# A change to a kernel

A Trainium2 kernel in raw Bass for eight cores. Each change is traced through the code before it is run; then its result is given, and at the end why.

## The inputs

From the reference program:

~~~python
kernel_name = 'mk_seq_postln_d1_jaxref_1024_450b25'
~~~

The reference program's inputs, by name, type and shape, before any split over the cores:

~~~text
L0_attn_input_tensor: float32 [8, 4096, 1024]
L0_attn_ln_gamma: float32 [1024]
L0_attn_ln_beta: float32 [1024]
L0_attn_W_in: float32 [1024, 4232]
L0_attn_b_in: float32 [4232]
L0_attn_A_log: float32 [8]
L0_attn_D_skip: float32 [8]
L0_attn_dt_bias: float32 [8]
L0_attn_W_out: float32 [2048, 1024]
L0_attn_b_out: float32 [1024]
L0_ffn_U1: float32 [1024, 256]
L0_ffn_V1: float32 [256, 4096]
L0_ffn_b1: float32 [4096]
L0_ffn_U2: float32 [4096, 256]
L0_ffn_V2: float32 [256, 1024]
L0_ffn_b2: float32 [1024]
~~~

## The kernel

This version passes the check below. Parts that the changes do not touch are left out, as marked.

~~~python
import numpy as np
from contextlib import ExitStack
import concourse.bass as bass
import concourse.mybir as mybir
from concourse.bass import AP
from concourse.bass_utils import run_bass_kernel_spmd
F32 = mybir.dt.float32
I32 = mybir.dt.int32
AF = mybir.ActivationFunctionType
ALU = mybir.AluOpType
D = 1024
SEQ = 4096
HEADS = 8
T = 512
NT = SEQ // T
NC = 4
EPS = 1e-5
RING = 6
WZ, WX, WO, WU2, WU1, WV1, WV2, WP = 0, 16, 32, 48, 56, 58, 66, 68
TZ, TX, TO = WZ, WX, WO
TP = 48
PAIR = {1: 4, 2: 5, 3: 3, 4: 0, 5: 1, 6: 6, 7: 2}
RAW = {1: 0, 2: 2, 6: 3}
COMB = {4: 0, 5: 1, 7: 2, 3: 3}
def build_nc():
    nc = bass.Bass("TRN2", target_bir_lowering=False)
    ctx = ExitStack()
    def din(name, shape):
        return nc.dram_tensor(name, shape, F32, kind="ExternalInput")
    dx = din("x", [SEQ, D])
    dxf = din("xf", [8, 128, SEQ])
    dw = din("wst", [84, 128, 1024])
    dwbc = din("wbc", [128, 8, 128])
    dwdt = din("wdt", [128, 8, 8])
    dbz = din("bz", [128, 16])
    dbx = din("bx", [1, 2048])
# ... lines 37 to 50 left out
    dout = nc.dram_tensor("out", [SEQ, D], F32, kind="ExternalOutput")
    dscr = nc.dram_tensor("scr", [2, 8, T], F32, kind="Internal")
    dwt = nc.dram_tensor("wt", [64, 128, 1024], F32, kind="Internal")
    def sb(name, *shape):
        return ctx.enter_context(nc.sbuf_tensor(name, list(shape), F32))
    uT = [sb("uT0", 128, 8, T), sb("uT1", 128, 8, T)]
    xst = [sb("xst0", 128, 1024), sb("xst1", 128, 1024)]
    r = sb("r", 128, NC, 1024)
    sz = [sb("sz0", 128, 4, T), sb("sz1", 128, 4, T)]
    xs = [sb("xs0", 128, NC, 512), sb("xs1", 128, NC, 512)]
    M = [sb("M0", 128, 2, 2, 384), sb("M1", 128, 2, 2, 384)]
    W = sb("W", 128, 2, 384)
    abc = sb("abc", 128, 2, T)
    S = sb("S", 128, 4608)
    MV = [sb("MV0", 128, T), sb("MV1", 128, T)]
# ... lines 66 to 68 left out
    ring = sb("ring", 128, RING, 1024)
    wbc = sb("wbcS", 128, 8, 128)
    wdt = sb("wdtS", 128, 8, 8)
    PT = sb("PT", 128, 2, T)
    Hs = sb("Hs", 128, 4, T)
# ... lines 74 to 106 left out
    tw = [S[:, i * 2048:(i + 1) * 2048].rearrange("p (a b) -> p a b", a=4) for i in range(2)]
    tw += [uT[1][:, i * 4:(i + 1) * 4, :] for i in range(2)]
    Wf = xst[1]
    Rb, Mb = xst[0][:, 0:512], xst[0][:, 512:1024]
    QT = PT
    PS = ctx.enter_context(nc.psum_tensor("PS", [128, 4096], F32))
    def ps(bank, n=512, off=0, p0=0, pn=128):
        return PS[p0:p0 + pn, bank * 512 + off:bank * 512 + off + n]
    def sem(name):
        return ctx.enter_context(nc.semaphore(name))
    pe_lnb, pe_dt, pe_bc, pe_z, pe_atm, pe_btm, pe_g = (
        sem(n) for n in ("pe_lnb", "pe_dt", "pe_bc", "pe_z", "pe_atm", "pe_btm", "pe_g"))
    pe_t, pe_p, pe_h, pe_q, pe_f, pe_xs, pe_y, pe_hinc, pe_o = (
        sem(n) for n in ("pe_t", "pe_p", "pe_h", "pe_q", "pe_f", "pe_xs", "pe_y", "pe_hinc", "pe_o"))
    pe_zp, pe_xp, pe_op = (sem(n) for n in ("pe_zp", "pe_xp", "pe_op"))
    v_u = sem("v_u")
    v_pro, v_st, v_dg, v_na, v_bc, v_a, v_stk, v_gb = (
        sem(n) for n in ("v_pro", "v_st", "v_dg", "v_na", "v_bc", "v_a", "v_stk", "v_gb"))
    v_x1T, v_e, v_mv, v_m, v_qt, v_xs, v_f, v_out, v_g, v_h, v_o, v_x1 = (
        sem(n) for n in ("v_x1T", "v_e", "v_mv", "v_m", "v_qt", "v_xs", "v_f", "v_out", "v_g", "v_h",
                         "v_o", "v_x1"))
    v_zc, v_xp, v_op, v_s3, v_sy, v_su, v_hp = (
        sem(n) for n in ("v_zc", "v_xp", "v_op", "v_s3", "v_sy", "v_su", "v_hp"))
    s_pro, s_l, s_w, s_z, s_e, s_mv, s_p, s_gelu, s_rm, s_uT, s_zc = (
        sem(n) for n in ("s_pro", "s_l", "s_w", "s_z", "s_e", "s_mv", "s_p", "s_gelu", "s_rm", "s_uT", "s_zc"))
    g_bw, g_b2, g_u, g_tw = (sem(n) for n in ("g_bw", "g_b2", "g_u", "g_tw"))
    d_res, d_out, d_scr, d_r, d_xf, d_abc = (
        sem(n) for n in ("d_res", "d_out", "d_scr", "d_r", "d_xf", "d_abc"))
    d_xst = [sem("d_xst%d" % i) for i in range(2)]
    d_tl, d_ts = ([sem("%s%d" % (n, i)) for i in range(4)] for n in ("d_tl", "d_ts"))
    d_w = [sem("d_w%d" % i) for i in range(RING)]
    d_late, d_xf0 = sem("d_late"), sem("d_xf0")
    d_row = [sem("d_row%d" % i) for i in range(NC)]
    n_res, n_late = 12, 6
    d_ts_all = [16 * (6 + 4)] * 4
    def zbase(j, q):
        return 28 * (j - 1) + 7 * q
    def xbase(j, g):
        return 14 * (j - 1) + 7 * g
    def z_weights(j, q, ns):
        return [((dw, WZ + 4 * q + RAW[n]) if n in RAW else (dwt, TZ + 4 * q + COMB[n]), pe_zp, zbase(j, q) + n)
                for n in ns]
    def o_weights(j, q, ns):
        return [((dw, WO + 4 * q + RAW[n]) if n in RAW else (dwt, TO + 4 * q + COMB[n]), pe_op, zbase(j, q) + n)
                for n in ns]
    def x_weights(j, g, ns):
        out = []
        for n in ns:
            for h in range(2):
                if n in RAW:
                    place = (dw, WX + 8 * g + 4 * h + RAW[n])
                else:
                    place = (dwt, TX + 8 * g + 4 * h + COMB[n])
                out.append((place, pe_xp, xbase(j, g) + n))
        return out
    first, rest = (1, 2, 3, 4), (5, 6, 7)
    stream = []
# ... lines 164 to 170 left out
    n_first = len(stream)
    for j in range(1, NT + 1):
        if j < NT:
            stream += z_weights(j, 0, first + rest)
        stream += [((dw, WU1 + i), pe_p, 2 * j) for i in range(2)]
# ... lines 176 to 180 left out
        stream += [((None, 15), pe_q, 16 * j)]
        if j < NT:
            stream += x_weights(j, 0, (1,))
        stream += [((dw, WV2 + i), pe_f, 4 * j) for i in range(2)]
        if j < NT:
            stream += x_weights(j, 0, first[1:] + rest) + z_weights(j, 1, first + rest)
            stream += o_weights(j, 0, first + rest) + z_weights(j, 2, first + rest)
# ... lines 188 to 194 left out
    def sync_program(e):
        for dst, src in (
            (ident[:], dident.ap()), (ones[:], dones.ap()), (gam[:], dgam.ap()), (bet[:], dbet.ap()),
            (wdt[:], dwdt.ap()), (wbc[:], dwbc.ap()), (bdt[:], dbdt.ap()), (dtb[:], ddtb.ap()),
            (Acol[:], dalog.ap()), (bBs[:], dbB.ap()), (bCs[64:128], dbC.ap()), (bz[:], dbz.ap()),
        ):
            e.dma_start(out=dst, in_=src).then_inc(d_res, 16)
        for n, ((tensor, place), _, _) in enumerate(stream):
# ... lines 203 to 217 left out
                            in_=AP(dwt, (TP + place) * 131072, [[1024, 128], [1, 512]])).then_inc(d_w[n % RING], 16)
                e.dma_start(out=ring[:, n % RING, 512:896],
                            in_=AP(dw, (WP + place) * 131072, [[1024, 128], [1, 384]])).then_inc(d_w[n % RING], 16)
                continue
            e.dma_start(out=ring[:, n % RING], in_=AP(tensor, place * 131072, [[1024, 128], [1, 1024]])).then_inc(
                d_w[n % RING], 16)
        e.wait_ge(d_out, 16 * NC * NT)
    def tensor_program(e):
        taken = 0
        def slot():
            nonlocal taken
            n = taken
            taken += 1
            e.wait_ge(d_w[n % RING], landed[n])
            return ring[:, n % RING]
        def ln_broadcast(j):
            e.wait_ge(v_dg, j + 1)
            if j == 1:
                e.wait_ge(v_h, 2)
            elif j:
                e.wait_ge(v_f, 4 * (j - 1))
            e.matmul(ps(6), ones[:, 0:128], Wf[:, 0:512], start=True, stop=True)
            e.matmul(ps(7), ones[:, 0:128], Wf[:, 512:1024], start=True, stop=True).then_inc(pe_lnb, 1)
        def dt_and_bc(j):
            e.wait_ge(s_uT, 8 * j + 8)
            if j:
                e.wait_ge(v_h, 8 * j)
            for k in range(8):
                mm = e.matmul(ps(6, p0=32 * (k % 4), pn=8), wdt[:, k, :], uT[j % 2][:, k, :], start=(k < 4), stop=(k >= 4))
            mm.then_inc(pe_dt, 1)
            for k in range(8):
                mm = e.matmul(ps(7), wbc[:, k, :], uT[j % 2][:, k, :], start=(k == 0), stop=(k == 7))
            mm.then_inc(pe_bc, 1)
        def z_group(q):
            for i in range(4):
                n = 4 * q + i
                if i % 2 == 0:
                    w = [slot(), slot()]
                if i >= 2 or q == 1:
                    e.wait_ge(s_z, n - 1)
                elif q >= 2:
                    e.wait_ge(v_o, 4 * (q - 2) + 3)
                for k in range(8):
                    o = (k % 4) * 256 + (i % 2) * 128
                    mm = e.matmul(ps(i % 2), w[k // 4][:, o:o + 128], uT[0][:, k, :], start=(k == 0), stop=(k == 7))
                mm.then_inc(pe_z, 1)
        def operand(n, a, combined, k, half):
            if n in (1, 2):
                return a[:, k + half * (n - 1), 0:256]
            if n in (5, 7):
                return a[:, k + (half if n == 7 else 0), 256:512]
            return combined[{4: 0, 3: 1, 6: 2}[n]][:, k, :]
        def z_product(j, q, n):
            a, x = ((0, 2) if q == 3 else (2, 0))
            bank = a if n in (1, 3, 5, 7) else x
            sc, vc = 16 * (j - 1) + 4 * q, 12 * (j - 1) + 3 * q
            if n == 3 and q == 0:
                e.wait_ge(v_su, j)
            if n == 5 and q == 0:
                e.wait_ge(v_s3, j)
            if n >= 3:
                done, count = {3: (s_zc, sc + 1), 4: (v_zc, vc + 1), 5: (s_zc, sc + 2),
                               6: (s_zc, sc + 3), 7: (v_zc, vc + 2)}[n]
                e.wait_ge(done, count)
            elif q == 0 and j == 1:
                e.wait_ge(v_o, 16)
            elif q == 0:
# ... lines 285 to 290 left out
            for i in range(2):
                for k in range(4):
                    mm = e.matmul(ps(bank, 256, i * 256), w[:, k * 256 + i * 128:k * 256 + (i + 1) * 128],
                                  operand(n, uT[j % 2], su, k, 4), start=(n in (1, 2, 4) and i == 0 and k == 0),
                                  stop=(k == 3), skip_group_check=True)
            mm.then_inc(pe_zp, 1)
        def x_product(j, g, n):
            bank = 0 if n in (1, 3, 5, 7) else 2
            if n >= 3:
                e.wait_ge(v_xp, xbase(j, g) + n - 2)
            elif g and n == 1:
                e.wait_ge(v_zc, 12 * (j - 1) + 9)
            elif g:
                e.wait_ge(s_zc, 16 * (j - 1) + 12)
            w = [slot(), slot()]
            for i in range(2):
                for k in range(4):
                    mm = e.matmul(ps(bank + i), operand(n, uT[j % 2], su, k, 4)[:, i * 128:(i + 1) * 128],
                                  w[k // 2][:, (k % 2) * 512:(k % 2 + 1) * 512], start=(n in (1, 2, 4) and k == 0),
                                  stop=(k == 3), skip_group_check=True)
            mm.then_inc(pe_xp, 1)
        def o_product(j, q, n):
# ... lines 313 to 331 left out
            for i in range(2):
                for k in range(2):
                    mm = e.matmul(ps(bank + i), operand(n, sz[q % 2], sy, k, 2)[:, i * 128:(i + 1) * 128],
                                  w[:, k * 512:(k + 1) * 512], start=(n in (1, 2, 4) and k == 0),
                                  stop=(k == 1), skip_group_check=True)
            mm.then_inc(pe_op, 1)
# ... lines 338 to 354 left out
        def ffn(j):
            x1T = uT[j % 2]
            e.wait_ge(v_x1, 4 * j + 4)
            for f in range(8):
                if f >= 4:
                    e.wait_ge(v_x1T, 8 * j + f - 3)
                elif f in (0, 2) and j + 1 < NT:
                    done, count = (v_zc, 12 * j + 3) if f == 0 else (s_zc, 16 * j + 4)
                    e.wait_ge(done, count)
# ... lines 364 to 366 left out
            w = [slot(), slot()]
            if j + 1 < NT:
                e.wait_ge(v_gb, j + 2)
            for mt in range(2):
# ... lines 371 to 377 left out
            def hidden(m):
                if m % 4 == 0:
                    w1[m // 4] = slot()
                if m >= 4:
                    e.wait_ge(s_gelu, 32 * j + m - 3)
                for k in range(2):
                    o = (m % 4) * 256 + k * 128
                    mm = e.matmul(ps(m % 4), w1[m // 4][:, o:o + 128], PT[:, k, :], start=(k == 0), stop=(k == 1))
                mm.then_inc(pe_h, 1)
            def second(p):
                w = slot()
                e.wait_ge(v_hp, 16 * j + p + 1)
                for n in (1, 2, 7, 3, 4, 5, 6):
                    o = PAIR[n] * 128
                    mm = e.matmul(ps(4 + (n - 1) // 2, 256, (n - 1) % 2 * 256), w[:, o:o + 128],
                                  operand(n, Hs[:, 2 * (p % 2):2 * (p % 2) + 2], hp[p % 2], 0, 1)
                                  if n in (1, 2, 5, 7) else hp[p % 2][:, {4: 0, 3: 1, 6: 2}[n], :],
                                  start=(p == 0 and n in (1, 3, 5, 7)), stop=(p == 15), skip_group_check=True)
                mm.then_inc(pe_q, 1)
            hidden(0)
# ... lines 398 to 403 left out
        def ffn_out(j):
            w = [slot(), slot()]
            e.wait_ge(v_qt, j + 1)
            for c in range(NC):
                if c >= 2:
                    e.wait_ge(v_f, 4 * j + c - 1)
                for n2 in range(2):
                    for k2 in range(2):
                        mm = e.matmul(ps(4 + 2 * (c % 2) + n2), QT[:, k2, c * 128:(c + 1) * 128],
                                      w[k2][:, n2 * 512:(n2 + 1) * 512], start=(k2 == 0), stop=(k2 == 1))
                mm.then_inc(pe_f, 1)
        def x_group(q):
            w = [slot(), slot(), slot(), slot()]
            for c in range(NC):
                n = 4 * q + c
                if c >= 2 or q == 1:
                    e.wait_ge(v_xs, n - 1)
                elif q >= 2:
                    e.wait_ge(v_o, 4 * (q - 2) + 4)
                for k in range(8):
                    mm = e.matmul(ps(2 + c % 2), uT[0][:, k, c * 128:(c + 1) * 128],
                                  w[k // 2][:, (k % 2) * 512:(k % 2 + 1) * 512], start=(k == 0), stop=(k == 7))
                mm.then_inc(pe_xs, 1)
        def ssm(j, q, b):
            n = 8 * j + 2 * q + b
            X, m, ts = xs[q % 2], M[q % 2], slice(b * 256, (b + 1) * 256)
            if j:
                e.wait_ge(v_xp, xbase(j, q // 2) + ((2, 7) if q % 2 == 0 else (6, 5))[b])
            else:
                e.wait_ge(v_xs, 4 * q + 2 * b + 2)
            e.wait_ge(v_m, n + 1)
            if n % 8:
                e.wait_ge(v_g, n)
            elif j:
                e.wait_ge(v_f, 4 * j)
            else:
                e.wait_ge(v_gb, 1)
            for hh in range(2):
                for pt in range(2):
                    pc = slice(hh * 256 + pt * 128, hh * 256 + (pt + 1) * 128)
                    e.matmul(ps(4 + hh, 256, pt * 256), X[:, 2 * b, pc], m[:, b, hh, 0:256],
                             start=(pt == 0), stop=False, skip_group_check=True)
                    e.matmul(ps(4 + hh, 128, pt * 256 + 128), X[:, 2 * b + 1, pc], m[:, b, hh, 256:384],
                             start=False, stop=False, skip_group_check=True)
            e.wait_ge(v_mv, 4 * j + q + 1)
            if n:
                e.wait_ge(v_h, n)
            for pt in range(2):
                for hh in range(2):
                    hp = slice(hh * 64, (hh + 1) * 64)
                    mm = e.matmul(ps(4 + hh, 256, pt * 256), hS[hp, q, pt * 128:(pt + 1) * 128], MV[q % 2][hp, ts],
                                  start=False, stop=True, skip_group_check=True)
            mm.then_inc(pe_y, 1)
            e.wait_ge(g_bw, 4 * j + q + 1)
            if j + 1 < NT and b == 0 and q == (0 if j else 1):
                e.wait_ge(s_rm, j + 2)
            for s in range(2):
                for hh in range(2):
                    mm = e.matmul(ps(6, 256, 0, hh * 64, 64), Bw[q % 2][:, 2 * b + s, hh, :],
                                  X[:, 2 * b + s, hh * 256:(hh + 1) * 256], start=(s == 0), stop=(s == 1))
            mm.then_inc(pe_hinc, 1)
        def o_group(q):
            w = [slot(), slot(), slot(), slot()]
            for c in range(NC):
                n = 4 * q + c
                e.wait_ge(v_g, 2 * q + c // 2 + 1)
                if c >= 2 or q == 3:
                    e.wait_ge(v_o, n - 1)
                elif c == 0:
                    e.wait_ge(s_z, 4 * (q + 1) + 4)
                else:
                    e.wait_ge(v_xs, 4 * (q + 1) + 4)
                for n2 in range(2):
                    for kk in range(4):
                        o = (kk % 2) * 512
                        mm = e.matmul(ps(2 * (c % 2) + n2), sz[q % 2][:, kk, c * 128:(c + 1) * 128],
                                      w[kk // 2 * 2 + n2][:, o:o + 512], start=(kk == 0), stop=(kk == 3))
                mm.then_inc(pe_o, 1)
        e.wait_ge(d_res, 16 * n_res)
        ln_broadcast(0)
        dt_and_bc(0)
        z_group(0)
        chain(0)
        x_group(0)
        z_group(1)
        ssm(0, 0, 0)
        x_group(1)
        ssm(0, 0, 1)
        o_group(0)
        z_group(2)
        ln_broadcast(1)
        ssm(0, 1, 0)
        x_group(2)
        ssm(0, 1, 1)
        o_group(1)
        z_group(3)
        ssm(0, 2, 0)
        x_group(3)
        ssm(0, 2, 1)
        ssm(0, 3, 0)
        o_group(2)
        ssm(0, 3, 1)
        o_group(3)
        for j in range(1, NT):
            dt_and_bc(j)
            for n in first + rest:
                z_product(j, 0, n)
            chain(j)
            ffn(j - 1)
            x_product(j, 0, 1)
            ffn_out(j - 1)
            x_product(j, 0, 2)
            x_product(j, 0, 3)
            if j + 1 < NT:
                ln_broadcast(j + 1)
            for n in first[3:] + rest:
                x_product(j, 0, n)
# ... lines 521 to 550 left out
            for n in first + rest:
                o_product(j, 3, n)
        ffn(NT - 1)
        ffn_out(NT - 1)
    def vector_program(e):
        e.memset(hS[:], 0.0)
        e.memset(stk[:], 0.0)
        def rsqrt(cs):
            e.drain()
            e.tensor_scalar(nv[:, cs], mv[:, cs, 1], EPS, None, ALU.add)
            e.drain()
            e.tensor_scalar(rs[:, cs].bitcast(I32), nv[:, cs].bitcast(I32), -0.5, float(0x5F3759DF), ALU.mult, ALU.add)
            e.tensor_scalar_mul(nv[:, cs], nv[:, cs], -0.5)
            e.drain()
            for _ in range(3):
                e.tensor_tensor(nt[:, cs], rs[:, cs], rs[:, cs], ALU.mult)
                e.drain()
                e.tensor_tensor(nt[:, cs], nt[:, cs], nv[:, cs], ALU.mult)
                e.drain()
                e.scalar_tensor_tensor(rs[:, cs], nt[:, cs], 1.5, rs[:, cs], ALU.add, ALU.mult)
                e.drain()
        def ln_rows(c, done):
            e.drain()
            for i in range(2):
                for h in range(2):
                    e.bn_stats(bst[:, c + i, h, :], r[:, c + i, h * 512:(h + 1) * 512])
            e.drain()
            for i in range(2):
                e.bn_aggr(mv[:, c + i, :], bst[:, c + i, :, :].rearrange("p a b -> p (a b)"))
            rsqrt(slice(c, c + 2))
            for i in range(c, c + 2):
                e.tensor_scalar(r[:, i, :], r[:, i, :], mv[:, i, 0:1], rs[:, i:i + 1],
                                ALU.subtract, ALU.mult).then_inc(done, 1)
        def row_stats(j, c):
            if j:
                e.wait_ge(d_xst[c % 2], 16 * (2 * (j - 1) + c // 2 + 1))
                rows = xst[c % 2][:]
            else:
                e.wait_ge(d_row[c], 16)
                rows = r[:, c, :]
            for i in range(2):
                st = e.bn_stats(bst[:, c, i, :], rows[:, i * 512:(i + 1) * 512])
            if j:
                st.then_inc(v_st, 1)
        def row_scales(j):
            e.drain()
            for c in range(NC):
                e.bn_aggr(mv[:, c, :], bst[:, c, :, :].rearrange("p a b -> p (a b)"))
            rsqrt(slice(0, NC))
            e.scalar_tensor_tensor(nm[:], mv[:, :, 0], -1.0, rs[:], ALU.mult, ALU.mult)
            e.drain()
        def row_diagonals(j):
            if j == 0:
                e.wait_ge(d_res, 16 * n_res)
            e.drain()
            for c in range(NC):
                e.tensor_scalar_mul(Wf[:, c * 128:(c + 1) * 128], ident[:], rs[:, c:c + 1])
            for c in range(NC):
                dg = e.tensor_scalar_mul(Wf[:, 512 + c * 128:512 + (c + 1) * 128], ident[:], nm[:, c:c + 1])
            dg.then_inc(v_dg, 1)
        def ln1(j):
            for c in range(NC):
                row_stats(j, c)
            row_scales(j)
            row_diagonals(j)
        def steps(j):
            e.wait_ge(pe_dt, j + 1)
            e.drain()
            e.tensor_scalar(dtx, ps(6, pn=8), bdt[:], None, ALU.add)
            e.drain()
            for g in range(1, 4):
                e.tensor_tensor(dtx, ps(6, p0=32 * g, pn=8), dtx, ALU.add)
                e.drain()
            e.scalar_tensor_tensor(dtn, dtx, -1.0, dtx, ALU.mult, ALU.min).then_inc(v_na, 1)
            e.wait_ge(pe_bc, j + 1)
            e.tensor_scalar(BfT[:], ps(7, p0=0, pn=64), bBs[:], None, ALU.add)
            e.tensor_scalar(C2[64:128, :], ps(7, p0=64, pn=64), bCs[64:128], None, ALU.add)
            e.tensor_scalar(C2[0:64, :], ps(7, p0=64, pn=64), bCs[64:128], None, ALU.add).then_inc(v_bc, 1)
            e.wait_ge(s_l, j + 1)
            e.scalar_tensor_tensor(stk[0:8, :], dtx, 0.0, dtl, ALU.max, ALU.add)
            e.drain()
            e.tensor_scalar(dtn, stk[0:8, :], Acol[:], None, ALU.mult)
            e.drain()
            if j:
                e.wait_ge(d_scr, 16 * j)
            for b in range(2):
                bs = slice(b * 256, (b + 1) * 256)
                sc = e.tensor_tensor_scan(aT[:, bs], dtn[:, bs], ones[0:8], 0.0, ALU.add, ALU.mult)
            sc.then_inc(v_a, 1)
            e.drain()
            e.tensor_copy(stk[32:40, :], aT[:])
            if j:
                z_add(j, 0, 2)
                u = uT[j % 2]
                e.tensor_tensor(u[:, 0:4, 256:512], u[:, 0:4, 0:256], u[:, 0:4, 256:512], ALU.subtract).then_inc(v_s3, 1)
            e.wait_ge(s_w, j + 1)
            e.tensor_tensor(stk[64:72, :], wT, stk[0:8, :], ALU.mult).then_inc(v_stk, 1)
        def columns(j):
            if j == 0:
                e.wait_ge(d_late, 16 * n_late)
            e.wait_ge(pe_btm, j + 1)
            if j:
                e.wait_ge(g_bw, 4 * j)
            e.tensor_copy(Btm[:], ps(4, 256).rearrange("p (a b) -> p a b", a=NC))
            e.wait_ge(pe_g, j + 1)
            e.tensor_tensor(Gm[:, 0, :], ps(7, 384), mask[:], ALU.mult)
            e.tensor_tensor(Gm[:, 1, :], ps(5, 384), mask[:], ALU.mult)
            e.wait_ge(pe_atm, j + 1)
            e.tensor_copy(atm[:], ps(6, 384).rearrange("p (a b) -> p a b", a=NC))
            e.drain().then_inc(v_gb, 1)
# ... lines 661 to 693 left out
        def carries(j, q):
            e.wait_ge(s_mv, 4 * j + q + 1)
            e.tensor_copy(el[q % 2][:], MV[q % 2][:, 255:512:256])
            e.drain()
            e.tensor_tensor(MV[q % 2][:], MV[q % 2][:], C2[:], ALU.mult).then_inc(v_mv, 1)
        def all_masks(j, q):
            differences(j, q)
            carries(j, q)
            masks(j, q, 0)
            masks(j, q, 1)
        def xs_out(j, q, c):
            n = 16 * j + 4 * q + c
            e.wait_ge(pe_xs, n + 1)
            if c == 0 and 4 * j + q >= 2:
                e.wait_ge(pe_hinc, 2 * (4 * j + q) - 2)
            e.tensor_tensor(xs[q % 2][:, c, :], ps(2 + c % 2), bxb[:, q * 512:(q + 1) * 512],
                            ALU.add).then_inc(v_xs, 1)
        def gate(j, q, b):
            n = 8 * j + 2 * q + b
            ts = slice(b * 256, (b + 1) * 256)
            e.wait_ge(pe_y, n + 1)
            e.wait_ge(s_z, 16 * j + 4 * q + 4)
            e.tensor_tensor(sz[q % 2][:, :, ts], PS[:, 2048:3072].rearrange("p (a b) -> p a b", a=4),
                            sz[q % 2][:, :, ts], ALU.mult).then_inc(v_g, 1)
            e.wait_ge(pe_hinc, n + 1)
            e.scalar_tensor_tensor(hS[:, q, :], hS[:, q, :], el[q % 2][:, b:b + 1], ps(6, 256),
                                   ALU.mult, ALU.add).then_inc(v_h, 1)
        def z_add(j, q, n):
            z = sz[q % 2]
            e.wait_ge(pe_zp, zbase(j, q) + n)
            e.wait_ge(s_zc, 16 * (j - 1) + 4 * q + {2: 1, 5: 3, 6: 2}[n])
            a, x = ((0, 2) if q == 3 else (2, 0))
            p = ps(a if n == 5 else x).rearrange("p (a b) -> p a b", a=2)
            dst = {2: z[:, 0:2, 0:256], 5: z[:, 2:4, 256:512], 6: z[:, 2:4, 0:256]}[n]
            e.tensor_tensor(dst, p, dst, ALU.add).then_inc(v_zc, 1)
# ... lines 729 to 742 left out
        def o_sum(j, q, n):
            e.wait_ge(pe_op, zbase(j, q) + n)
            a, x = ((0, 2) if q in (0, 3) else (2, 0))
            bank = a if n in (1, 3, 5, 7) else x
            p = PS[:, bank * 512:(bank + 2) * 512].rearrange("p (a b) -> p a b", a=2)
            c = 2 if n in (4, 5, 7) else 0
            d = 0 if n in (1, 2, 7) else 512
            dst = r[:, c:c + 2, d:d + 512]
            e.drain()
            e.tensor_tensor(dst, p, dst, ALU.add).then_inc(v_op, 1)
        def y_parts(j, q):
            z = sz[q % 2]
            a11, a12, a21, a22 = z[:, 0:2, 0:256], z[:, 2:4, 0:256], z[:, 0:2, 256:512], z[:, 2:4, 256:512]
            if 4 * (j - 1) + q:
                e.wait_ge(pe_op, zbase(j, q) - 1)
            e.drain()
            e.tensor_tensor(sy[0], a21, a22, ALU.add)
            e.drain()
            e.tensor_tensor(sy[1], sy[0], a11, ALU.subtract)
            e.tensor_tensor(a21, a11, a21, ALU.subtract)
            e.drain()
            e.tensor_tensor(sy[2], a12, sy[1], ALU.subtract).then_inc(v_sy, 1)
        def scaled(j, i):
            u = uT[j % 2][:, 2 * i:2 * i + 2, :]
            e.tensor_tensor(u, u, Rb.unsqueeze(1).broadcast_to([128, 2, 512]), ALU.mult)
            e.drain()
            e.tensor_tensor(u, u, Mb.unsqueeze(1).broadcast_to([128, 2, 512]), ALU.add).then_inc(v_u, 1)
        def u_part(j, i):
            u = uT[j % 2]
            if i == 0:
                e.wait_ge(s_uT, 8 * j + 8)
                if j == 1:
                    for w in range(2):
# ... lines 776 to 779 left out
            elif i == 1:
                e.drain()
                e.tensor_tensor(su[1], su[0], u[:, 0:4, 0:256], ALU.subtract)
            else:
                e.drain()
                e.tensor_tensor(su[2], u[:, 4:8, 0:256], su[1], ALU.subtract).then_inc(v_su, 1)
        def residual(j):
            if j:
                e.wait_ge(d_r, 16 * j)
            for c in range(NC):
                e.scalar_tensor_tensor(r[:, c, :], r[:, c, :], 2.0, bob[:], ALU.mult, ALU.add)
            e.drain()
        def o_out(j, q, c):
            e.wait_ge(pe_o, 16 * j + 4 * q + c + 1)
            e.tensor_tensor(r[:, c, :], PS[:, 2 * (c % 2) * 512:2 * (c % 2) * 512 + 1024], r[:, c, :],
                            ALU.add).then_inc(v_o, 1)
        def ffn_sum(j, c):
            e.wait_ge(pe_f, 4 * j + c + 1)
            e.wait_ge(g_b2, 4 * j + c + 1)
            b0 = 2048 + 1024 * (c % 2)
            e.drain()
            e.tensor_tensor(r[:, c, :], PS[:, b0:b0 + 1024], r[:, c, :], ALU.add).then_inc(v_f, 1)
        def x1_copies(j):
            for f in range(8):
                e.wait_ge(pe_t, 8 * j + f + 1)
                e.tensor_copy(uT[j % 2][:, f, :], ps(f % 4)).then_inc(v_x1T, 1)
        def hidden_parts(j, p):
            h, o = Hs[:, 2 * (p % 2):2 * (p % 2) + 2], hp[p % 2]
            a11, a12, a21, a22 = h[:, 0, 0:256], h[:, 1, 0:256], h[:, 0, 256:512], h[:, 1, 256:512]
            e.wait_ge(s_gelu, 32 * j + 2 * p + 2)
            if 16 * j + p >= 2:
                e.wait_ge(pe_q, 16 * j + p - 1)
            e.tensor_tensor(o[:, 0], a21, a22, ALU.add)
            e.drain()
            e.tensor_tensor(o[:, 1], o[:, 0], a11, ALU.subtract)
            e.tensor_tensor(a21, a11, a21, ALU.subtract)
            e.drain()
            e.tensor_tensor(o[:, 2], a12, o[:, 1], ALU.subtract).then_inc(v_hp, 1)
        def q_copies(j):
            e.wait_ge(pe_q, 16 * (j + 1))
            def p(n):
                return ps(4 + (n - 1) // 2, 256, (n - 1) % 2 * 256)
            q11, q12, q21, q22 = QT[:, 0, 0:256], QT[:, 1, 0:256], QT[:, 0, 256:512], QT[:, 1, 256:512]
            e.tensor_copy(q11, p(1))
            e.drain()
            e.tensor_tensor(q12, p(3), q11, ALU.add)
            e.drain()
            e.tensor_tensor(q22, p(5), q12, ALU.add)
            e.tensor_tensor(q11, p(2), q11, ALU.add)
            e.drain()
            e.tensor_tensor(q21, p(7), q22, ALU.add)
            e.tensor_tensor(q12, p(4), q12, ALU.add)
            e.drain()
            e.tensor_tensor(q22, p(4), q22, ALU.add)
            e.tensor_tensor(q12, p(6), q12, ALU.add)
            e.drain().then_inc(v_qt, 1)
        ln1(0)
        e.tensor_add(bdt[:], bdt[:], dtb[:])
        e.wait_ge(s_pro, 1)
        e.tensor_scalar_mul(Acol[:], Acol[:], -1.0)
        e.wait_ge(s_rm, 1)
        e.wait_ge(d_xf0, 16)
        for i in range(1, 4):
            scaled(0, i)
        steps(0)
        columns(0)
        all_masks(0, 0)
        for c in range(NC):
            xs_out(0, 0, c)
        gate(0, 0, 0)
        all_masks(0, 1)
        for c in range(NC):
            xs_out(0, 1, c)
        gate(0, 0, 1)
        residual(0)
        for c in range(NC):
            o_out(0, 0, c)
        ln1(1)
        gate(0, 1, 0)
        all_masks(0, 2)
        for c in range(NC):
# ... lines 861 to 866 left out
        all_masks(0, 3)
        e.wait_ge(s_rm, 2)
        e.wait_ge(d_xf, 16)
        for c in range(NC):
            xs_out(0, 3, c)
            scaled(1, c)
        gate(0, 2, 1)
        gate(0, 3, 0)
# ... lines 875 to 881 left out
        for c in range(NC):
            o_out(0, 3, c)
            if c == 1:
                ln_rows(0, v_x1)
        for j in range(1, NT):
            steps(j)
            ln_rows(2, v_x1)
# ... lines 889 to 901 left out
            for i in range(4):
                hidden_parts(j - 1, 4 + i)
                if j + 1 < NT:
                    row_stats(j + 1, i)
            hidden_parts(j - 1, 8)
            if j + 1 < NT:
                row_scales(j + 1)
            hidden_parts(j - 1, 9)
            if j + 1 < NT:
                row_diagonals(j + 1)
            for p in range(10, 16):
# ... lines 913 to 928 left out
            x_sum(j, 0, 6)
            if j + 1 < NT:
                e.wait_ge(s_rm, j + 2)
                e.wait_ge(d_xf, 16 * (j + 1))
                scaled(j + 1, 0)
                scaled(j + 1, 1)
            x_sum(j, 0, 7)
            if j + 1 < NT:
                scaled(j + 1, 2)
                scaled(j + 1, 3)
            gate(j, 0, 0)
            residual(j)
# ... lines 941 to 979 left out
            for n in first:
                o_sum(j, 2, n)
                if n < 4 and j + 1 < NT:
                    u_part(j + 1, n - 1)
            gate(j, 3, 1)
# ... lines 985 to 993 left out
            o_sum(j, 3, 7)
        j = NT - 1
        ln_rows(2, v_x1)
        x1_copies(j)
        for p in range(16):
            hidden_parts(j, p)
        q_copies(j)
        ffn_sum(j, 0)
        ffn_sum(j, 1)
        ln_rows(0, v_out)
        ffn_sum(j, 2)
        ffn_sum(j, 3)
        ln_rows(2, v_out)
    def scalar_program(e):
        def ln_copies(j):
            e.wait_ge(pe_lnb, j + 1)
            e.activation(Rb, ps(6), AF.Identity)
            e.activation(Mb, ps(7), AF.Identity).then_inc(s_rm, 1)
        def affine(j):
            for f in ((2, 3, 0, 4, 5, 1, 6, 7) if j == 0 else range(8)):
                if j == 0 and f < 2:
                    e.wait_ge(g_u, f + 1)
                else:
                    e.wait_ge(v_u, f // 2 if j == 0 else 4 * j + f // 2)
                e.activation(uT[j % 2][:, f, :], uT[j % 2][:, f, :], AF.Identity, scale=gam[:, f:f + 1],
                             bias=bet[:, f:f + 1]).then_inc(s_uT, 1)
        def silu(q):
            for i in range(4):
                ft = 4 * q + i
                e.wait_ge(pe_z, ft + 1)
                e.activation(sz[q % 2][:, i, :], ps(i % 2), AF.Silu, bias=bz[:, ft:ft + 1]).then_inc(s_z, 1)
        def z_put(j, q, n):
            z = sz[q % 2]
            e.wait_ge(pe_zp, zbase(j, q) + n)
            a, x = ((0, 2) if q == 3 else (2, 0))
            p = ps(x if n == 4 else a).rearrange("p (a b) -> p a b", a=2)
            dst = {1: z[:, 0:2, 0:256], 3: z[:, 2:4, 0:256], 4: z[:, 2:4, 256:512], 7: z[:, 0:2, 256:512]}[n]
            e.activation(dst, p, AF.Identity).then_inc(s_zc, 1)
        def z_silu(j, q):
            e.wait_ge(v_zc, 12 * (j - 1) + 3 * q + 3)
            e.drain()
            for i in range(4):
                ft = 4 * q + i
                z = sz[q % 2][:, i, :]
                e.activation(z, z, AF.Silu, bias=bz[:, ft:ft + 1]).then_inc(s_z, 1)
        def exps(j, q):
            n = 4 * j + q
            e.wait_ge(d_abc, 16 * (n + 1))
            if n >= 2:
                e.wait_ge(pe_y, 2 * n - 2)
            for hh in range(2):
                hp = slice(hh * 64, (hh + 1) * 64)
                mvx = e.activation(MV[q % 2][hp, :], abc[hp, hh, :], AF.Exp)
            mvx.then_inc(s_mv, 1)
            e.wait_ge(v_e, n + 1)
            mf = M[q % 2][:].rearrange("p a b c -> p (a b c)")
            e.activation(mf, mf, AF.Exp).then_inc(s_e, 1)
        def softplus(j):
            e.wait_ge(v_na, j + 1)
            e.activation(dtl, dtn, AF.Exp)
            e.drain()
            e.activation(dtl, dtl, AF.Ln, bias=ones[64:72, 0:1]).then_inc(s_l, 1)
        def step_weights(j):
            e.wait_ge(v_a, j + 1)
            for b in range(2):
                bs = slice(b * 256, (b + 1) * 256)
                wx = e.activation(wT[:, bs], aT[:, bs], AF.Exp, scale=-1.0, bias=aT[:, b * 256 + 255:b * 256 + 256])
            wx.then_inc(s_w, 1)
        def hidden(j):
            for mt in range(2):
                e.wait_ge(pe_p, 2 * j + mt + 1)
                e.activation(PT[:, mt, :], ps(4 + mt), AF.Identity).then_inc(s_p, 1)
            for m in range(32):
                n = 32 * j + m
                e.wait_ge(pe_h, n + 1)
                if n >= 4:
                    e.wait_ge(pe_q, n // 2 - 1)
                e.activation(Hs[:, m % 4], ps(m % 4), AF.Gelu_apprx_tanh, bias=b1[:, m:m + 1]).then_inc(s_gelu, 1)
        e.dma_start(out=uT[0][:], in_=AP(dxf, 0, [[SEQ, 128], [128 * SEQ, 8], [1, T]])).then_inc(d_xf0, 16)
        e.wait_ge(d_res, 16 * n_res)
        e.activation(Acol[:], Acol[:], AF.Exp).then_inc(s_pro, 1)
        ln_copies(0)
        affine(0)
        softplus(0)
        step_weights(0)
        silu(0)
        exps(0, 0)
        silu(1)
        exps(0, 1)
        silu(2)
        ln_copies(1)
        exps(0, 2)
        silu(3)
        exps(0, 3)
        affine(1)
        for j in range(1, NT):
            softplus(j)
            z_put(j, 0, 1)
            step_weights(j)
            for n in (3, 4, 7):
                z_put(j, 0, n)
            z_silu(j, 0)
            exps(j, 0)
            hidden(j - 1)
            exps(j, 1)
            if j + 1 < NT:
                ln_copies(j + 1)
            for n in (1, 3, 4, 7):
                z_put(j, 1, n)
            z_silu(j, 1)
            for n in (1, 3, 4, 7):
                z_put(j, 2, n)
            z_silu(j, 2)
            if j + 1 < NT:
                affine(j + 1)
            exps(j, 2)
            exps(j, 3)
            for n in (1, 3, 4, 7):
                z_put(j, 3, n)
            z_silu(j, 3)
        hidden(NT - 1)
    def gpsimd_program(e):
        def load_rows(j, c):
            if c < 2:
                if j > 1:
                    e.wait_ge(v_st, 4 * (j - 2) + c + 3)
                    e.wait_ge(v_u, 4 * (j - 1) + 3)
                else:
                    e.wait_ge(g_u, 2)
                    e.wait_ge(v_u, 3)
                e.wait_ge(pe_lnb, j)
            elif c >= 2:
                e.wait_ge(v_st, 4 * (j - 1) + c - 1)
            e.dma_start(out=xst[c % 2][:], in_=AP(dx, (j * T + c * 128) * D, [[D, 128], [1, D]])).then_inc(
                d_xst[c % 2], 16)
        def load_features(j):
            if j >= 2:
                e.wait_ge(pe_p, 2 * (j - 1))
            else:
                for i in range(2, 4):
                    e.wait_ge(d_ts[i], d_ts_all[i])
            e.dma_start(out=uT[j % 2][:], in_=AP(dxf, j * T, [[SEQ, 128], [128 * SEQ, 8], [1, T]])).then_inc(d_xf, 16)
        def scaled():
            e.wait_ge(s_rm, 1)
            e.wait_ge(d_xf0, 16)
            for f in range(2):
                e.tensor_tensor(uT[0][:, f, :], uT[0][:, f, :], Rb, ALU.mult)
            e.drain()
            for f in range(2):
                e.tensor_tensor(uT[0][:, f, :], uT[0][:, f, :], Mb, ALU.add).then_inc(g_u, 1)
        def spread(j, q):
            n = 4 * j + q
            if n:
                e.wait_ge(v_e, n)
                e.wait_ge(s_mv, n)
            e.dma_start(out=abc[:], in_=AP(dscr, (j % 2) * 8 * T + 2 * q * T, [[0, 128], [T, 2], [1, T]])).then_inc(
                d_abc, 16)
        def weighted_b(j, q):
            n = 4 * j + q
            if q == 0:
                e.wait_ge(v_gb, j + 1)
            if n >= 2:
                e.wait_ge(pe_hinc, 2 * n - 2)
            for c in range(NC):
                for hh in range(2):
                    h = 64 + 2 * q + hh
                    bw = e.tensor_scalar(Bw[q % 2][:, c, hh, :], Btm[:, c, :], atm[:, c, h:h + 1], None, ALU.mult)
            bw.then_inc(g_bw, 1)
        def parts(i):
            place = 4 * (i // 2) * 131072 + i % 2 * 512
            raw = AP(dw, place, [[1024, 128], [131072, 4], [1, 512]])
            if i < 24:
                return raw, [AP(dwt, place, [[1024, 128], [131072, 4], [1, 512]])]
            return raw, [AP(dwt, (TP + 4 * (i - 24)) * 131072 + c * 128, [[1024, 128], [131072, 4], [1, 128]])
                         for c in range(4)]
        def load_part(i):
            if i >= 4:
                e.wait_ge(d_ts[i % 4], 16 * (i // 4))
            e.dma_start(out=tw[i % 4], in_=parts(i)[0]).then_inc(d_tl[i % 4], 16)
        def combine(i):
            t = tw[i % 4]
            if i + 2 < 28:
                load_part(i + 2)
            e.wait_ge(d_tl[i % 4], 16 * (i // 4 + 1))
            e.tensor_tensor(t[:, 0], t[:, 1], t[:, 0], ALU.subtract)
            e.tensor_tensor(t[:, 1], t[:, 3], t[:, 1], ALU.subtract)
            e.drain()
            e.tensor_tensor(t[:, 3], t[:, 3], t[:, 0], ALU.subtract)
            e.drain()
            e.tensor_tensor(t[:, 2], t[:, 2], t[:, 3], ALU.subtract).then_inc(g_tw, 1)
            e.wait_ge(g_tw, i + 1)
            stores = parts(i)[1]
            for c, out in enumerate(stores):
                src = t if len(stores) == 1 else t[:, c].rearrange("p (a b) -> p a b", a=4)
                e.dma_start(out=out, in_=src).then_inc(d_ts[i % 4], 16)
        def spread_first(j):
            e.wait_ge(v_a, j + 1)
            e.dma_start(out=dscr.ap()[j % 2], in_=aT[:]).then_inc(d_scr, 16)
            e.wait_ge(d_scr, 16 * (j + 1))
            spread(j, 0)
        def store(j):
            for c in range(NC):
                e.wait_ge(v_out, 4 * j + c + 1)
                e.dma_start(out=AP(dout, (j * T + c * 128) * D, [[D, 128], [1, D]]), in_=r[:, c, :]).then_inc(d_out, 16)
        def load_residual(j):
            e.wait_ge(d_out, 16 * NC * j)
            e.dma_start(out=r[:], in_=AP(dx, j * T * D, [[D, 128], [128 * D, NC], [1, D]])).then_inc(d_r, 16)
        def add_b2(j):
            e.wait_ge(pe_t, 8 * (j + 1))
            for c in range(NC):
                e.tensor_tensor(r[:, c, :], r[:, c, :], b2b[:], ALU.add).then_inc(g_b2, 1)
        for c in range(NC):
            e.dma_start(out=r[:, c, :], in_=AP(dx, c * 128 * D, [[D, 128], [1, D]])).then_inc(d_row[c], 16)
        scaled()
        load_part(0)
        load_part(1)
        spread_first(0)
        weighted_b(0, 0)
        spread(0, 1)
        load_rows(1, 0)
        load_rows(1, 1)
        weighted_b(0, 1)
        for i in range(0, 8):
            combine(i)
        spread(0, 2)
        for i in range(8, 15):
            combine(i)
        load_rows(1, 2)
        load_rows(1, 3)
        weighted_b(0, 2)
        for i in range(15, 28):
            combine(i)
        load_features(1)
        spread(0, 3)
        weighted_b(0, 3)
        for j in range(1, NT):
            spread_first(j)
            weighted_b(j, 0)
            spread(j, 1)
            add_b2(j - 1)
            if j + 1 < NT:
                load_features(j + 1)
                for c in range(NC):
                    load_rows(j + 1, c)
            weighted_b(j, 1)
            spread(j, 2)
            store(j - 1)
            load_residual(j)
            weighted_b(j, 2)
            spread(j, 3)
            weighted_b(j, 3)
        add_b2(NT - 1)
        store(NT - 1)
    with nc.Block("mamba_ffn", no_gpsimd_drain=True) as B:
        B.tensor(tensor_program)
# ... lines 1249 to 1252 left out
    ctx.close()
    return nc
def _prep_shared(L0_attn_W_in, L0_attn_b_in, L0_attn_A_log, L0_attn_D_skip,
                 L0_attn_dt_bias, L0_attn_W_out, L0_attn_b_out, L0_attn_ln_gamma,
# ... lines 1257 to 1273 left out
    m["wst"] = c(np.concatenate([wz, wx, wo, u2, u1, v1, v2, wp], axis=0))
    m["wbc"] = c(W[:, 4096:4224].reshape(8, 128, 128).transpose(1, 0, 2))
    m["wdt"] = c(W[:, 4224:4232].reshape(8, 128, 8).transpose(1, 0, 2))
    m["bz"] = c(b[0:2048].reshape(16, 128).T)
    m["bx"] = c(b[2048:4096].reshape(1, 2048))
# ... lines 1279 to 1292 left out
    m["onesc"] = np.ones((128, 256), np.float32)
    return m
def kernel(L0_attn_input_tensor, L0_attn_ln_gamma, L0_attn_ln_beta, L0_attn_W_in,
           L0_attn_b_in, L0_attn_A_log, L0_attn_D_skip, L0_attn_dt_bias,
# ... lines 1297 to 1312 left out
    out = np.stack([np.asarray(r["out"], np.float32) for r in res.results])
    return out
~~~

## The check

Each version is built for the chip and then run in the instruction-level simulator with its race detector on. The run must end, and the outputs must be finite and agree with the reference within bounds. A version can fail by a data race, a semaphore race, a deadlock, NaN or inf, wrong values, a read of memory that it has not written, or a refusal by the build. The simulator fills memory that was never written with NaN and refuses most reads of bytes that still belong to an earlier tile.

## Change 1, to the kernel above

~~~diff
--- before.py
+++ after.py
@@ -129,7 +129,7 @@
         sem(n) for n in ("v_zc", "v_xp", "v_op", "v_s3", "v_sy", "v_su", "v_hp"))
     s_pro, s_l, s_w, s_z, s_e, s_mv, s_p, s_gelu, s_rm, s_uT, s_zc = (
         sem(n) for n in ("s_pro", "s_l", "s_w", "s_z", "s_e", "s_mv", "s_p", "s_gelu", "s_rm", "s_uT", "s_zc"))
-    g_bw, g_b2, g_u, g_tw = (sem(n) for n in ("g_bw", "g_b2", "g_u", "g_tw"))
+    g_bw, g_b2, g_tw = (sem(n) for n in ("g_bw", "g_b2", "g_tw"))
     d_res, d_out, d_scr, d_r, d_xf, d_abc = (
         sem(n) for n in ("d_res", "d_out", "d_scr", "d_r", "d_xf", "d_abc"))
     d_xst = [sem("d_xst%d" % i) for i in range(2)]
@@ -233,15 +233,22 @@
         def ln_broadcast(j):
             e.wait_ge(v_dg, j + 1)
             if j == 1:
-                e.wait_ge(v_h, 2)
+                e.wait_ge(v_h, 3)
             elif j:
                 e.wait_ge(v_f, 4 * (j - 1))
             e.matmul(ps(6), ones[:, 0:128], Wf[:, 0:512], start=True, stop=True)
             e.matmul(ps(7), ones[:, 0:128], Wf[:, 512:1024], start=True, stop=True).then_inc(pe_lnb, 1)
         def dt_and_bc(j):
+            if j == 0:
+                for k in range(8):
+                    e.wait_ge(s_uT, k + 1)
+                    dt = e.matmul(ps(6, p0=32 * (k % 4), pn=8), wdt[:, k, :], uT[0][:, k, :], start=(k < 4), stop=(k >= 4))
+                    bc = e.matmul(ps(7), wbc[:, k, :], uT[0][:, k, :], start=(k == 0), stop=(k == 7))
+                dt.then_inc(pe_dt, 1)
+                bc.then_inc(pe_bc, 1)
+                return
             e.wait_ge(s_uT, 8 * j + 8)
-            if j:
-                e.wait_ge(v_h, 8 * j)
+            e.wait_ge(v_h, 8 * j)
             for k in range(8):
                 mm = e.matmul(ps(6, p0=32 * (k % 4), pn=8), wdt[:, k, :], uT[j % 2][:, k, :], start=(k < 4), stop=(k >= 4))
             mm.then_inc(pe_dt, 1)
@@ -455,7 +462,7 @@
                                   start=False, stop=True, skip_group_check=True)
             mm.then_inc(pe_y, 1)
             e.wait_ge(g_bw, 4 * j + q + 1)
-            if j + 1 < NT and b == 0 and q == (0 if j else 1):
+            if j + 1 < NT and (q, b) == ((0, 0) if j else (1, 1)):
                 e.wait_ge(s_rm, j + 2)
             for s in range(2):
                 for hh in range(2):
@@ -491,9 +498,9 @@
         ssm(0, 0, 1)
         o_group(0)
         z_group(2)
-        ln_broadcast(1)
         ssm(0, 1, 0)
         x_group(2)
+        ln_broadcast(1)
         ssm(0, 1, 1)
         o_group(1)
         z_group(3)
@@ -839,7 +846,7 @@
         e.tensor_scalar_mul(Acol[:], Acol[:], -1.0)
         e.wait_ge(s_rm, 1)
         e.wait_ge(d_xf0, 16)
-        for i in range(1, 4):
+        for i in range(4):
             scaled(0, i)
         steps(0)
         columns(0)
@@ -1010,11 +1017,8 @@
             e.activation(Rb, ps(6), AF.Identity)
             e.activation(Mb, ps(7), AF.Identity).then_inc(s_rm, 1)
         def affine(j):
-            for f in ((2, 3, 0, 4, 5, 1, 6, 7) if j == 0 else range(8)):
-                if j == 0 and f < 2:
-                    e.wait_ge(g_u, f + 1)
-                else:
-                    e.wait_ge(v_u, f // 2 if j == 0 else 4 * j + f // 2)
+            for f in range(8):
+                e.wait_ge(v_u, 4 * j + f // 2 + 1)
                 e.activation(uT[j % 2][:, f, :], uT[j % 2][:, f, :], AF.Identity, scale=gam[:, f:f + 1],
                              bias=bet[:, f:f + 1]).then_inc(s_uT, 1)
         def silu(q):
@@ -1081,8 +1085,8 @@
         silu(1)
         exps(0, 1)
         silu(2)
+        exps(0, 2)
         ln_copies(1)
-        exps(0, 2)
         silu(3)
         exps(0, 3)
         affine(1)
@@ -1117,10 +1121,7 @@
             if c < 2:
                 if j > 1:
                     e.wait_ge(v_st, 4 * (j - 2) + c + 3)
-                    e.wait_ge(v_u, 4 * (j - 1) + 3)
-                else:
-                    e.wait_ge(g_u, 2)
-                    e.wait_ge(v_u, 3)
+                e.wait_ge(v_u, 4 * j)
                 e.wait_ge(pe_lnb, j)
             elif c >= 2:
                 e.wait_ge(v_st, 4 * (j - 1) + c - 1)
@@ -1133,14 +1134,6 @@
                 for i in range(2, 4):
                     e.wait_ge(d_ts[i], d_ts_all[i])
             e.dma_start(out=uT[j % 2][:], in_=AP(dxf, j * T, [[SEQ, 128], [128 * SEQ, 8], [1, T]])).then_inc(d_xf, 16)
-        def scaled():
-            e.wait_ge(s_rm, 1)
-            e.wait_ge(d_xf0, 16)
-            for f in range(2):
-                e.tensor_tensor(uT[0][:, f, :], uT[0][:, f, :], Rb, ALU.mult)
-            e.drain()
-            for f in range(2):
-                e.tensor_tensor(uT[0][:, f, :], uT[0][:, f, :], Mb, ALU.add).then_inc(g_u, 1)
         def spread(j, q):
             n = 4 * j + q
             if n:
@@ -1176,12 +1169,12 @@
                 load_part(i + 2)
             e.wait_ge(d_tl[i % 4], 16 * (i // 4 + 1))
             e.tensor_tensor(t[:, 0], t[:, 1], t[:, 0], ALU.subtract)
-            e.tensor_tensor(t[:, 1], t[:, 3], t[:, 1], ALU.subtract)
-            e.drain()
-            e.tensor_tensor(t[:, 3], t[:, 3], t[:, 0], ALU.subtract)
-            e.drain()
+            e.tensor_tensor(t[:, 1], t[:, 3], t[:, 1], ALU.subtract).then_inc(g_tw, 1)
+            e.wait_ge(g_tw, 3 * i + 1)
+            e.tensor_tensor(t[:, 3], t[:, 3], t[:, 0], ALU.subtract).then_inc(g_tw, 1)
+            e.wait_ge(g_tw, 3 * i + 2)
             e.tensor_tensor(t[:, 2], t[:, 2], t[:, 3], ALU.subtract).then_inc(g_tw, 1)
-            e.wait_ge(g_tw, i + 1)
+            e.wait_ge(g_tw, 3 * i + 3)
             stores = parts(i)[1]
             for c, out in enumerate(stores):
                 src = t if len(stores) == 1 else t[:, c].rearrange("p (a b) -> p a b", a=4)
@@ -1204,7 +1197,6 @@
                 e.tensor_tensor(r[:, c, :], r[:, c, :], b2b[:], ALU.add).then_inc(g_b2, 1)
         for c in range(NC):
             e.dma_start(out=r[:, c, :], in_=AP(dx, c * 128 * D, [[D, 128], [1, D]])).then_inc(d_row[c], 16)
-        scaled()
         load_part(0)
         load_part(1)
         spread_first(0)
@@ -1213,15 +1205,15 @@
         load_rows(1, 0)
         load_rows(1, 1)
         weighted_b(0, 1)
-        for i in range(0, 8):
+        for i in range(0, 12):
             combine(i)
         spread(0, 2)
-        for i in range(8, 15):
+        for i in range(12, 18):
             combine(i)
         load_rows(1, 2)
         load_rows(1, 3)
         weighted_b(0, 2)
-        for i in range(15, 28):
+        for i in range(18, 28):
             combine(i)
         load_features(1)
         spread(0, 3)
~~~

### Trace

1. Hunks in order.
   - `g_u` is deleted.
   - `ln_broadcast(1)` waits `v_h` 3 instead of 2. It writes banks 6 and 7.
   - `dt_and_bc(0)` interleaves its dt (bank 6) and bc (bank 7) matmuls, with `s_uT` waits 1..8.
   - The `s_rm` guard in `ssm` moves for j=0 from (1,0) to (1,1).
   - On PE, `ln_broadcast(1)` moves from before `ssm(0,1,0)` to after `x_group(2)`.
   - Vector runs `scaled(0, i)` for i=0..3 rather than 1..3.
   - `affine` goes in f order on `v_u`.
   - Scalar puts `exps(0,2)` before `ln_copies(1)`.
   - `load_rows` waits `v_u` 4*j.
   - Pool's `scaled` and its call go.
   - `combine` uses three `g_tw` increments in place of drains.
   - The `combine` split points become 12 and 18.

2. Is any `g_u` reference left? The printed users were `affine`, `load_rows` and Pool `scaled`, and all three are rewritten. Sync's middle lines are left out and are not judged.

3. `v_u` arithmetic. Each `scaled` call increments once, on its final add. After chunk 0 the total is 4, and after chunk j it is 4(j+1). `e.wait_ge(v_u, 4 * j + f // 2 + 1)` gives 1,1,2,2,3,3,4,4 for j=0, 5,5,...,8,8 for j=1 and 29..32 for j=7. Each value is exactly the increment of the call that wrote features 2i and 2i+1. The old form was one lower because Pool took one pair in chunk 0. The counts agree.

4. The new Vector call `scaled(0, 0)` reads `uT[0]`, `Rb` and `Mb`. Before it stand `e.wait_ge(s_rm, 1)` and `e.wait_ge(d_xf0, 16)`, and `e.drain()` sits between mult and add. Pool's removed waits were those same two, so nothing is lost.

5. `load_rows(1, 0)` overwrites xst[0], which holds `Rb` and `Mb`. Are all readers finished? Readers in chunk 0 are now only the four Vector calls, and `v_u` 4 covers them. For j=2 the wait is 8, reached after `scaled(1, 3)`; for j=7 it is 28, after chunk 6. `load_rows(1, 1)` overwrites `Wf`, and `pe_lnb` 1 covers PE's read.

6. `dt_and_bc(0)`. `s_uT` now rises in feature order, so value k+1 means feature k is written. WAR on banks 6 and 7: `ln_copies(0)` reads both. `s_uT` 1 follows `v_u` 1, which follows `s_rm` 1, which the second copy posts. Flags: k=0..3 start in four different 32-partition quadrants of bank 6 and k=4..7 accumulate there; bank 7 starts only at k=0. Interleaving two banks mixes no zero regions, since the Trainium skill's PSUM page confines a `first_mm` clear to the output's bank and written quadrants.

7. `dt.then_inc(pe_dt, 1)` sits on the k=7 dt matmul while the k=7 bc matmul may still run. Vector then reads bank 6 only; its bank 7 reads stand behind `e.wait_ge(pe_bc, j + 1)`. No collision follows.

8. The relocated `ln_broadcast(1)`. Bank 6 was last written by the state matmuls of `ssm(0,1,0)` (n=2), and `gate(0,1,0)` reads it and posts `v_h` 3. The wait on 3 covers that read. Bank 7 was last read by `columns(0)`, earlier on Vector. `Wf` is filled by `ln1(1)`, which comes before `gate(0,1,0)` on Vector, and `v_dg` 2 guards it too.

9. Next writers of banks 6 and 7. `ssm(0,1,1)` writes bank 6 after `v_h` 3 and now `s_rm` 2, posted by `ln_copies(1)` after both copies. `ssm(0,1,0)` needs no such guard any more because it precedes the broadcast. For j=1..6 the guard stays at (0,0). Bank 7 is next written by `dt_and_bc(1)`, after `s_uT` 16.

10. Does the new order form a cycle? Following it by hand:
    - PE `ssm(0,1,0)` needs the masks and carries of q=1, which `all_masks(0,1)` makes before `ln1(1)`, and `g_bw` 2, posted before combine 0.
    - PE `x_group(2)`: c=0 needs `v_o` 4; c=2 needs `v_xs` 9, from `xs_out(0,2,0)`. Vector places that call after `all_masks(0,2)` (the lines after its loop head are left out).
    - `carries(0,2)` waits `s_mv` 3, from `exps(0,2)`.
    - `exps(0,2)` waits `d_abc` 48, `pe_y` 2 and `v_e` 3. The old scalar order would have put it behind `ln_copies(1)`, hence behind a broadcast that is now behind `x_group(2)`. The hunk placing `exps(0,2)` first removes that cycle.
    - `silu(2)` before it needs `z_group(2)`, earlier on PE.

11. Pool's side of that chain. `spread(0, 2)` follows combines 0..11 and waits `v_e` 2 and `s_mv` 2, both from q=1 work. The combines wait only on their own DMAs and `g_tw`. `load_rows(1, 2)` waits `v_st` 1 and `load_rows(1, 3)` waits 2. Those come from `row_stats(1,0)` and `row_stats(1,1)`, whose first rows were loaded before combine 0. Combines 12..17 only delay them, so `ln1(1)` ends, `gate(0,1,0)` runs and the chain advances. `spread(0, 3)` later waits `v_e` 3 and `s_mv` 3, from q=2, whose spread is already issued.

12. `ln_copies(1)` overwrites xst[0], where `load_rows(1, 2)` landed. `row_stats(1,2)` reads it before `row_diagonals(1)`, then `v_dg` 2, then `pe_lnb` 2. The order closes.

13. `combine`. Increments per part are three, so targets are 1,2,3 for i=0, 40,41,42 for i=13 and 82,83,84 for i=27. All come from Pool in order. The third subtraction needs `t[:, 0]` from the first, though only the second increments. Can the second finish without the first? The Trainium skill's GPSIMD page has each core take up instruction N+1 only after its own share of N, with completion requiring all eight cores. So the second's completion implies the first's. `t[:, 3]` is waited for by 3i+2, and the stores by 3i+3. The second overwrites `t[:, 1]`, which the first reads, at the same partitions of each core; the two stood with nothing between them before the change as well.

14. Tile reuse in the combines is unchanged: `load_part(i + 2)` still waits `d_ts`. The three segments cover 0..11, 12..17 and 18..27, which is 28 parts, so `d_ts_all` of 160 (six single stores plus four) still holds before `load_features(1)`.

15. Ring slots: `ln_broadcast` takes none, so the order of `slot()` calls matches `stream` as before.

16. Weighing. No fault was found on the printed lines. The riskiest new access is the broadcast into bank 6 between two state updates; `e.wait_ge(v_h, 3)` closes it before, and the (1,1) `s_rm` guard after. The riskiest order, `x_group(2)` ahead of the broadcast, is closed by moving `exps(0, 2)`. The forecast is that the version passes.

Verdict before the run: it passes the check (chance of passing: 90 in 100).

### Result

The version passed the check. It also gave the right result on a Trainium2 chip.

## Why change 1 passed

A near version deadlocked:

~~~text
DeadlockException: Deadlock detected!
simulate(): machine quiescent with 5 timeline(s) still parked — deadlock:
  Core 0: ACT waits for PE, PE waits for DVE, DVE waits for ACT.
  Core 0: ACT is stuck at I-15729 (EventSemaphore, just before kernel.py:1017): pe_lnb (Sem100) is 1 and must be >= 2. PE I-435 (Matmult, kernel.py:240) would add 1, but comes 21 instructions after I-414, where PE is stuck; 6 more instructions would add to it.
[cut]
~~~

From that version to this one:

~~~diff
--- before.py
+++ after.py
@@ -1086,6 +1086,6 @@
         exps(0, 1)
         silu(2)
+        exps(0, 2)
         ln_copies(1)
-        exps(0, 2)
         silu(3)
         exps(0, 3)
~~~

The place most likely to break was the order around the second broadcast. On PE, `ln_broadcast(1)` now follows `x_group(2)`, whose third tile waits for `v_xs`, posted by `xs_out` for q=2. Vector reaches that only after `all_masks(0, 2)`, where `carries` waits `s_mv` 3, posted by `exps(0, 2)`. The line that keeps this acyclic is `exps(0, 2)` standing before `ln_copies(1)` on the scalar engine.

The near version differs only in having those two lines swapped. Its message fits: ACT is stuck because `pe_lnb` "is 1 and must be >= 2", which is the wait in `ln_copies(1)`. The matmul that would add 1 lies 21 instructions beyond the point where PE is stuck. PE waits for DVE and DVE for ACT. The printed part gives PE's stop only as I-414. Counting each printed call as one instruction, the 21 steps back from the second broadcast matmul pass the first one, the `v_h` and `v_dg` waits, the eight matmuls and the wait of tile c=3 and the eight matmuls of c=2, and end at the `v_xs` 9 wait of c=2 in `x_group(2)`. DVE's stop is not printed; it is likely the `s_mv` wait in `carries(0, 2)`.

The rule comes from the code: each engine's program meets its waits in order, so an increment placed behind a wait that depends on it never comes. Banks 6 and 7 stay safe through `e.wait_ge(v_h, 3)` before the broadcast and the `s_rm` guard at (1, 1) after it.

The trace in hindsight. The forecast was right, and step 10 decided it: it found the cycle that the old scalar order would make and the hunk that removes it. Step 14 is right that tile reuse is unchanged, but too broad in "`load_part(i + 2)` still waits `d_ts`": `if i >= 4:` skips that wait for parts 0 to 3, so the calls for parts 2 and 3 do not wait; those buffers have no earlier store from a combine. Its total holds: six single stores plus four make 10, times 16 is 160. The `v_u`, `g_tw` and `s_uT` counts recount correctly. Step 10 relied on the left-out Vector lines for the place of `xs_out(0,2,0)`; the run agrees with it. The pass settles the doubts for the simulator, and the chip gave the right result.

To carry over. When a broadcast is moved later on one engine past work that waits for other engines, follow that work's semaphores to the engine that consumes the broadcast, and check that what it must post stands before its wait for the broadcast.
